# A change to a kernel

A Trainium2 kernel in Tile for eight cores. Each change is traced through the code before it is run; then its result is given, and at the end why.

## The inputs

From the reference program:

~~~python
kernel_name = 'mk_decoder_postln_d1_seqx_r8_066f24'
~~~

The reference program's inputs, by name, type and shape, before any split over the cores:

~~~text
x: bfloat16 [4, 256, 256]
ctx_512: bfloat16 [4, 256, 64]
L0_attn_w_qkv: bfloat16 [768, 256]
L0_attn_b_qkv: bfloat16 [768]
L0_attn_w_out: bfloat16 [256, 256]
L0_attn_b_out: bfloat16 [256]
L0_xattn_W0: bfloat16 [8, 64, 32]
L0_xattn_a_self0: bfloat16 [8, 32]
L0_xattn_a_neigh0: bfloat16 [8, 32]
L0_xattn_b0: bfloat16 [8, 32]
L0_xattn_W1: bfloat16 [8, 256, 32]
L0_xattn_a_self1: bfloat16 [8, 32]
L0_xattn_a_neigh1: bfloat16 [8, 32]
L0_xattn_b1: bfloat16 [8, 32]
L0_ffn_gate_w: bfloat16 [16, 256]
L0_ffn_expert_gate_w: bfloat16 [16, 176, 256]
L0_ffn_expert_up_w: bfloat16 [16, 176, 256]
L0_ffn_expert_down_w: bfloat16 [16, 256, 176]
L0_ffn_shared_gate_w: bfloat16 [704, 256]
L0_ffn_shared_up_w: bfloat16 [704, 256]
L0_ffn_shared_down_w: bfloat16 [256, 704]
L0_ffn_shared_expert_gate_w: bfloat16 [1, 256]
~~~

## The kernel

This version passes the check below. Parts that the changes do not touch are left out, as marked.

~~~python
import numpy as np, ml_dtypes
from concourse import mybir, bass
from concourse.libnrt import PhysicalAddress, logical_to_physical_core_id, get_dma_mask_from_physical
BF = mybir.dt.bfloat16
F32 = mybir.dt.float32
ALU = mybir.AluOpType
ACT = mybir.ActivationFunctionType
AX = mybir.AxisListType
NEG = -1.0e30
def input_shard_spec():
    b = ("core_a", "core_b")
    c = ("core_a", "core_b", "hbm")
# ... lines 13 to 22 left out
def dest(arm, r):
    lg = arm.logical - arm.logical % 8 + r
    ph = logical_to_physical_core_id(lg, arm.node_id_4, trn_type="TRN2")
    pa = PhysicalAddress.from_phys(ph, node_id=arm.node_id_4)
    return pa, get_dma_mask_from_physical(arm.pa.phys, ph)
def tables():
    bf = ml_dtypes.bfloat16
    ident = np.eye(128, dtype=np.float32)
    P = np.arange(128)
# ... lines 32 to 34 left out
    cs = lambda pos: (np.cos(pos[:, None] * freq[None]), np.sin(pos[:, None] * freq[None]))
# ... lines 36 to 38 left out
    ctf = np.concatenate([c0, c1, s0, s1] + dg + [e8], 1).astype(np.float32)
    pt, pf = [], []
    for p in range(2):
        rows = np.concatenate([64 * p + np.arange(64), 128 + 64 * p + np.arange(64)])
# ... lines 43 to 48 left out
def kernel(tc, ins, outs):
    nc = tc.nc
    V, S, P, T, SP = nc.vector, nc.scalar, nc.gpsimd, nc.tensor, nc.sync
    out = outs[0]
    g = lambda n: ins[n]
    ct_np, cf_np, pt_np, pf_np = tables()
    ctab_d = nc.inline_tensor(ct_np, name="ctab_d")
    ctf_d = nc.inline_tensor(cf_np, name="ctf_d")
# ... lines 57 to 69 stand in the diff
        every2 = sb.tile([128, 8, 1024], BF, name="every2")
        h0T = sb.tile([128, 256], BF, name="h0T")
        pair = sb.tile([128, 2, 256], BF, name="pair")
        res = sb.tile([128, 256], BF, name="res")
        every = sb.tile([128, 8, 256], BF, name="every")
        psp = SP.partition_id()
        pv = V.partition_id()
        pvec = V.snap(pv % 2)
        xb = sb.tile([128, 2, 256], BF, name="xb")
        SP.dma_start(out=xb[:], in_=g("x")[0].rearrange("(t p) d -> p t d", p=128))
        ctab = sb.tile([128, 136], BF, name="ctab")
        S.dma_start(out=ctab[:], in_=ctab_d[:, :])
# ... lines 82 to 84 left out
        S.activation(out=dum[:, 0:1], in_=pexp[:], func=ACT.Exp)
        ctf = sb.tile([128, 67], F32, name="ctf")
        S.dma_start(out=ctf[:], in_=ctf_d[:, :])
        wqkv = sb.tile([128, 6, 256], BF, name="wqkv")
        wq_v = g("L0_attn_w_qkv").rearrange("(t p) d -> p t d", p=128)
        SP.dma_start(out=wqkv[:, 2:6, :], in_=wq_v[:, 2:6, :])
        bq = sb.tile([1, 768], BF, name="bq")
        S.dma_start(out=bq[:], in_=g("L0_attn_b_qkv").rearrange("(t f) -> t f", t=1))
# ... lines 93 to 100 stand in the diff
        ptab = sb.tile([128, 384], BF, name="ptab")
        ptf = sb.tile([128, 2, 16], F32, name="ptf")
        SP.dma_start(out=ptf[:].rearrange("p t j -> p (t j)"), in_=ptf_d[bass.ds(psp % 2, 1), :, :].rearrange("a p f -> (a p) f"))
        SP.dma_start(out=ptab[:], in_=ptab_d[bass.ds(psp % 2, 1), :, :].rearrange("a p f -> (a p) f"))
        rows = sb.tile([1, 4, 256], BF, name="rows")
        wg = sb.tile([110, 2, 4, 256], BF, name="wg")
        for i, (ne, ns) in enumerate((("L0_ffn_expert_gate_w", "L0_ffn_shared_gate_w"), ("L0_ffn_expert_up_w", "L0_ffn_shared_up_w"))):
            ev = g(ne).rearrange("e f h -> (e f) h")
            SP.dma_start(out=wg[:, i, 0:3, :], in_=ev[0:330, :].rearrange("(c p) h -> p c h", p=110))
            SP.dma_start(out=wg[0:22, i, 3, :], in_=ev[330:352, :])
            SP.dma_start(out=wg[22:110, i, 3, :], in_=g(ns)[:, :])
        dn = sb.tile([128, 2, 440], BF, name="dn")
        for e in range(2):
            SP.dma_start(out=dn[:, :, e * 176:(e + 1) * 176], in_=g("L0_ffn_expert_down_w")[e].rearrange("(c p) f -> p c f", p=128))
        SP.dma_start(out=dn[:, :, 352:440], in_=g("L0_ffn_shared_down_w").rearrange("(c p) f -> p c f", p=128))
# ... lines 116 to 122 stand in the diff
            SP.dma_start(out=W1[:, c, :, :], in_=g("L0_xattn_W1")[:, c * 128:(c + 1) * 128, :].rearrange("h p o -> p h o"))
        ab1 = sb.tile([128, 2, 256], BF, name="ab1")
        SP.dma_start(out=ab1[:, 0, :], in_=g("L0_xattn_a_self1").rearrange("(t h) o -> t (h o)", t=1).to_broadcast([128, 256]))
        SP.dma_start(out=ab1[:, 1, :], in_=g("L0_xattn_a_neigh1").rearrange("(t h) o -> t (h o)", t=1).to_broadcast([128, 256]))
        gw = sb.tile([17, 256], BF, name="gw")
        SP.dma_start(out=gw[0:16, :], in_=g("L0_ffn_gate_w")[:, :])
        SP.dma_start(out=gw[16:17, :], in_=g("L0_ffn_shared_expert_gate_w")[:, :])
        ident = ctab[:, 0:128]
        dcol = ctab[:, 128:136]
        cosK = ctf[:, 0:32].rearrange("p (c j) -> p c j", c=2)
        sinK = ctf[:, 32:64].rearrange("p (c j) -> p c j", c=2)
        mask_q = ptab[:, 0:256]
        maskT0, maskT1 = ptab[:, 256:320], ptab[:, 320:384]
        def st(shape, dt, name):
            return sb.tile(shape, dt, name=name)
        ones = st([1, 256], BF, "ones")
        scr = st([128, 512], BF, "scr")
        identf = st([128, 128], F32, "identf")
        Ka = st([128, 2, 16, 32], BF, "Ka")
        Qa = st([128, 16, 32], BF, "Qa")
        Va = st([128, 2, 16, 17], BF, "Va")
        PT0 = st([128, 4, 2, 2, 128], BF, "PT0")
        PT1 = st([128, 4, 2, 2, 128], BF, "PT1")
        xT = st([128, 2, 256], BF, "xT")
        xTo = st([128, 2, 2, 64], BF, "xTo")
        wkvT = st([128, 2, 512], BF, "wkvT")
        wqT = st([128, 2, 256], BF, "wqT")
        woT = st([128, 2, 256], BF, "woT")
        KT = st([128, 4, 256], BF, "KT")
        QT = st([128, 4, 128], BF, "QT")
# ... lines 153 to 159 stand in the diff
        pr0 = st([64, 2, 8, 32], F32, "pr0")
        pr1 = st([128, 2, 2, 8, 32], F32, "pr1")
        wtp = [st([(64, 128)[l], l + 1, 4, 32], BF, f"wtp{l}") for l in range(2)]
        wsp = [st([(64, 128)[l], l + 1, 2, 4, 32], BF, f"wsp{l}") for l in range(2)]
        Lt = [st([128, 2, 128], BF, f"Lt{l}") for l in range(2)]
        Rt = [st([128, 256], BF, f"Rt{l}") for l in range(2)]
        R2 = st([128, 256], BF, "R2")
        e0 = st([128, 4, 2, 256], F32, "e0")
        fh = [st([128, 2, 8, 33], BF, f"fh{l}") for l in range(2)]
        fl = [st([128, 2, 8, 32], BF, f"fl{l}") for l in range(2)]
        gwT = st([128, 2, 17], BF, "gwT")
        ctSf = ctS[:].rearrange("f p c r -> f (p c r)")
        Qaf = Qa[:].rearrange("p h j -> p (h j)")
        Qa4 = Qa[:].rearrange("p (t i) j -> p t i j", t=4)
        MM = dict(skip_group_check=True)
        with tc.collective(replica_groups=[list(range(8))], shared_outs=[every1[:], every2[:], pair[:], every[:]], sems=4) as cc, \
                tc.manual_schedule(engines={mybir.EngineType.PE, mybir.EngineType.DVE, mybir.EngineType.Activation, mybir.EngineType.Pool}):
            V.memset(scr[:], 0.25)
            V.memset(ones[:], 1.0)
            V.memset(every[:], 0.0)
            P.memset(Ka[:, :, :, 16:32], 0.0)
# ... lines 181 to 274 stand in the diff
                    for b in range(2):
                        r0 = 32 * (i0 + b)
# ... lines 277 to 290 stand in the diff
                    T.matmul(c0[:, b, :, 0:64], lhsT=ident, rhs=maskT0.unsqueeze(1).to_broadcast([128, 2, 64]), start=True, stop=False, **MM)
                    T.matmul(c1[:, b], lhsT=ident, rhs=maskT1.unsqueeze(1).to_broadcast([128, 2, 64]), start=False, stop=False, **MM)
                for tt in range(2):
                    t = t0 + tt
                    for b in range(2):
                        r0 = 32 * (i0 + b)
                        T.matmul(c0[:, b, tt, :], lhsT=KT[r0:r0 + 32, t, 0:128], rhs=QT2[r0:r0 + 32, t, :], start=False, stop=True, tile_position=(r0, 0), **MM)
                    for b in range(2):
                        r0 = 32 * (i0 + b)
                        T.matmul(c1[:, b, tt, :], lhsT=KT[r0:r0 + 32, t, 128:256], rhs=QT2[r0:r0 + 32, t, 64:128], start=False, stop=True, tile_position=(r0, 0), **MM)
                S.activation(out=PT0[:, q], in_=c0, func=ACT.Exp, scale=0.25)
                S.activation(out=PT1[:, q, :, :, 64:128], in_=c1, func=ACT.Exp, scale=0.25)
            def pvmm(q):
                t0, i0 = 2 * (q // 2), 2 * (q % 2)
                for b in range(2):
                    for tt in range(2):
# ... lines 307 to 383 stand in the diff
            pvmm(3)
            rd = st([128, 16], F32, "rd")
# ... lines 386 to 392 stand in the diff
            oT = st([128, 2, 128], BF, "oT")
# ... lines 394 to 401 stand in the diff
                    stt = st([128, 1, 6], F32, "st" + nm)
                    V.bn_stats(out=stt[:, 0, :], in_=src)
                V.bn_aggr(out=mv[:], in_=stt[:])
                ve = st([128, 1], F32, "ve" + nm)
                V.tensor_scalar(out=ve[:], in0=mv[:, 1:2], scalar1=1e-5, scalar2=k, op0=ALU.add, op1=ALU.mult)
                rs = st([128, 1], F32, "rstd" + nm)
                P.tensor_tensor(out=rs[:], in0=ve[:], in1=pexp[:], op=ALU.pow)
                return mv, rs
# ... lines 410 to 416 stand in the diff
            rs1 = st([128, 1], F32, "rs1")
            nb1 = st([128, 1], F32, "nb1")
# ... lines 419 to 424 stand in the diff
            h1 = st([128, 256], F32, "h1")
            st2 = st([128, 2, 6], F32, "st2")
# ... lines 427 to 449 stand in the diff
                    V.reciprocal(out=rd[:], in_=hp[:, :, 32])
                    num, rdb = hp[:, :, 0:32], rd[:].unsqueeze(2).to_broadcast([128, 4, 32])
                    mn = wk.tile([128, 4, 32], F32, name="mn", tag="mn")
                    V.scalar_tensor_tensor(out=mn[:], in0=num, scalar=0.0, in1=rdb, op0=ALU.min, op1=ALU.mult)
                    ee = wk.tile([128, 4, 32], F32, name="ee", tag="ee")
                    S.activation(out=ee[:], in_=mn[:], func=ACT.Exp)
                    hx = wk.tile([128, 4, 32], F32, name="hx", tag="hx")
                    V.tensor_tensor(out=hx[:], in0=num, in1=rdb, op=ALU.mult)
                    cs = slice(k * 128, (k + 1) * 128)
# ... lines 459 to 467 stand in the diff
                        if k == 1:
                            S.activation(out=dum[:, 1:2], in_=ee[:, 0, 0:1], func=ACT.Silu)
            def fin(z, mx, act):
                zs = wk.tile([128, 2, 256], BF, name="zs", tag="zs")
                if act:
                    nm = wk.tile([128, 1], F32, name="nm", tag="nm")
                    V.tensor_scalar(out=nm[:], in0=mx[:, 1:2], scalar1=-1.0, scalar2=None, op0=ALU.mult)
                    S.activation(out=zs[:, 1, :], in_=z[:, 1, :], func=ACT.Identity, bias=nm[:, 0:1], scale=1.0)
                for j in range(2 - act):
                    V.tensor_scalar(out=zs[:, j, :], in0=z[:, j, :], scalar1=mx[:, j:j + 1], scalar2=None, op0=ALU.subtract)
                return zs
            def zp0(i):
                z = wk.tile([128, 2, 256], BF, name="z", tag="z")
                mx = wk.tile([128, 2], F32, name="mx", tag="mx")
                for j in range(2):
                    V.tensor_tensor_reduce(out=z[:, j, :], in0=e0[:, i, j, :], in1=Ab[:], scale=1.0, scalar=-3e38, op0=ALU.add, op1=ALU.max, accum_out=mx[:, j:j + 1])
                return fin(z, mx, 1 if i in (1, 2) else 0)
            g0 = Gat(0, zp0)
# ... lines 486 to 503 stand in the diff
                ms = [e for e in range(16) if mask >> e & 1]
                pm, sm = sum(1 << e for e in ms[:8]), sum(1 << e for e in ms[8:16])
                paS, _ = dest(arm, me)
# ... lines 507 to 524 stand in the diff
                ps = Wt[i]
                w0 = 32 * ((i + 1) % 4)
                for j in range(2):
                    T.matmul(ps[:, 0, j, :], lhsT=Lt[1][32 * i:32 * i + 32, j, :], rhs=Rt[1][32 * i:32 * i + 32, :], start=(j == 0), stop=True, tile_position=(32 * i, 0), **MM)
                    T.matmul(ps[:, 1, j, :], lhsT=dcol[w0:w0 + 32, 2 * i + j:2 * i + j + 1].to_broadcast([32, 128]), rhs=R2[w0:w0 + 32, :], start=False, stop=True, tile_position=(w0, 0), **MM)
                r = wk.tile([128, 2, 256], F32, name="r", tag="r")
                S.activation(out=r[:], in_=ps[:, 0], func=ACT.Relu, scale=0.8)
                z = wk.tile([128, 2, 256], BF, name="z", tag="z")
                mx = wk.tile([128, 2], F32, name="mx", tag="mx")
# ... lines 534 to 575 stand in the diff
                sls[r] = sl = wk.tile([128, 440], F32, name="sl", tag="sl")
                S.activation(out=sl[:], in_=gus[r][:, 0, 0:440], func=ACT.Silu)
            def Gh(r):
                hids[r] = hid = wk.tile([128, 440], BF, name="hid", tag="hid")
# ... lines 580 to 586 stand in the diff
                S.copy(out=hT[0:110], in_=hps[0:110])
# ... lines 588 to 606 stand in the diff
            V.tensor_scalar(out=dd[:], in0=lp[:, 0:16], scalar1=m8[:, 0:1], scalar2=None, op0=ALU.subtract)
            th = st([128, 17], F32, "th")
# ... lines 609 to 618 stand in the diff
            V.reciprocal(out=den[:], in_=den[:])
            V.scalar_tensor_tensor(out=den[:], in0=th[:, 0:16], scalar=1.0, in1=den[:], op0=ALU.add, op1=ALU.mult)
# ... lines 621 to 629 stand in the diff
            for r in range(8):
                Hh(r)
                if r + 2 < 8:
                    G(r + 2)
# ... lines 634 to 636 left out
                    Gh(r + 2)
            mv, rs = ln_stats(y2[:], "3")
            V.tensor_scalar(out=res[:], in0=y2[:], scalar1=mv[:, 0:1], scalar2=rs[:, 0:1], op0=ALU.subtract, op1=ALU.mult)
            for arm in tc.SwitchCoreId([mybir.EngineType.Pool]):
# ... lines 641 to 652 stand in the diff
~~~

## The check

Each version is built for the chip and then run in the instruction-level simulator with its race detector on. The run must end, and the outputs must be finite and agree with the reference within bounds. A version can fail by a data race, a semaphore race, a deadlock, NaN or inf, wrong values, a read of memory that it has not written, or a refusal by the build. The simulator fills memory that was never written with NaN and refuses most reads of bytes that still belong to an earlier tile. Tile gives a tile its slot at its first write; tiles of one tag take their slots in the order in which the code first writes them, while other ready work may be reordered; a deadlock over slots is found when the kernel is built. The race detector takes semaphore waits and drains, with what follows from them, as order. Queue order serves between TensorE's matmuls and transposes, except in the row-tile case below; on another engine it does not order a compute instruction's write after an earlier compute instruction's read, whatever the distance. It also counts as data races, when nothing orders them, two engines on one PSUM bank and 32-partition quadrant, reads included; two matmuls from different row tiles of one tiling mode into one bank and quadrant; and two Pool instructions in which different Q7 cores both read or both write the same 16 partitions, the cores being counted from each operand's start partition. A wait on an engine's compute instruction covers its earlier compute instructions. Most reads of SBUF or PSUM bytes last written under another tensor's name are refused, padding included.

## Change 1, to the kernel above

~~~diff
--- before.py
+++ after.py
@@ -57,13 +57,11 @@
     ptab_d = nc.inline_tensor(pt_np, name="ptab_d")
     ptf_d = nc.inline_tensor(pf_np, name="ptf_d")
     with tc.sbuf_pool(name="sb", bufs=1) as sb, tc.sbuf_pool(name="wk", bufs=3) as wk, \
-            tc.psum_pool(name="pb", bufs=2) as pb, tc.psum_pool(name="ps", bufs=2) as psd, tc.psum_pool(name="po", bufs=1) as po:
-        def big(dt=F32, shape=(128, 1024)):
-            return pb.tile(list(shape), dt, name="big", tag="big")
-        def om(tag, dt=F32, shape=(128, 512)):
-            return po.tile(list(shape), dt, name="om" + tag, tag=tag)
-        def sd(dt=F32, shape=(128, 512)):
-            return psd.tile(list(shape), dt, name="sd", tag="sd")
+            tc.psum_pool(name="pp", bufs=1) as pp:
+        cnt = [0]
+        def pt(bank, shape, dt=F32):
+            cnt[0] += 1
+            return pp.tile(list(shape), dt, name=f"p{cnt[0]}b{bank}", offset=2048 * bank)
         mine1 = sb.tile([128, 1760], BF, name="mine1")
         every1 = sb.tile([128, 8, 1760], BF, name="every1")
         mine2 = sb.tile([128, 1024], BF, name="mine2")
@@ -93,8 +91,9 @@
         SP.dma_start(out=wqkv[:, 0:2, :], in_=wq_v[:, 0:2, :])
         ctxb = sb.tile([128, 2, 64], BF, name="ctxb")
         S.dma_start(out=ctxb[:], in_=g("ctx_512")[0].rearrange("(t p) d -> p t d", p=128))
-        W0 = sb.tile([64, 8, 32], BF, name="W0")
-        P.dma_start(out=W0[:], in_=g("L0_xattn_W0").rearrange("h f o -> f h o"))
+        W0 = sb.tile([65, 8, 32], BF, name="W0")
+        P.dma_start(out=W0[0:64], in_=g("L0_xattn_W0").rearrange("h f o -> f h o"))
+        S.dma_start(out=W0[64:65], in_=g("L0_xattn_b0").rearrange("(t h) o -> t h o", t=1))
         ab0 = sb.tile([64, 2, 256], BF, name="ab0")
         P.dma_start(out=ab0[:, 0, :], in_=g("L0_xattn_a_self0").rearrange("(t h) o -> t (h o)", t=1).to_broadcast([64, 256]))
         P.dma_start(out=ab0[:, 1, :], in_=g("L0_xattn_a_neigh0").rearrange("(t h) o -> t (h o)", t=1).to_broadcast([64, 256]))
@@ -116,7 +115,6 @@
         wout = sb.tile([128, 2, 256], BF, name="wout")
         SP.dma_start(out=wout[:], in_=g("L0_attn_w_out").rearrange("(t p) d -> p t d", p=128))
         SP.dma_start(out=rows[:, 1, :], in_=g("L0_attn_b_out").rearrange("(t f) -> t f", t=1))
-        SP.dma_start(out=rows[:, 2, :], in_=g("L0_xattn_b0").rearrange("(t h) o -> t (h o)", t=1))
         SP.dma_start(out=rows[:, 3, :], in_=g("L0_xattn_b1").rearrange("(t h) o -> t (h o)", t=1))
         W1 = sb.tile([128, 2, 8, 32], BF, name="W1")
         for c in range(2):
@@ -153,7 +151,7 @@
         QT2 = st([128, 4, 128], BF, "QT2")
         kt = [st([128, 2, 16, 8, 2], F32, f"kt{i}") for i in range(2)]
         qt = [st([128, 16, 8, 2], F32, f"qt{i}") for i in range(2)]
-        ctS = st([64, 2, 2, 64], BF, "ctS")
+        ctS = st([65, 2, 2, 64], BF, "ctS")
         cto = st([64, 128], BF, "cto")
         wst0 = st([64, 2, 8], BF, "wst0")
         wst1 = st([128, 2, 2, 8], BF, "wst1")
@@ -181,94 +179,132 @@
             P.memset(Ka[:, :, :, 16:17], 1.0)
             P.memset(Qa[:, :, 16:32], 0.0)
             P.memset(Va[:, :, :, 16:17], 1.0)
-            def warm(n, c=512):
-                ps = sd()
+            def warm(n, bank, c=512):
+                ps = pt(bank, (128, 512))
                 for _ in range(n):
                     T.matmul(ps[:, 0:c], lhsT=scr[:, 0:128], rhs=scr[:, 0:c], start=True, stop=True, **MM)
-            warm(5)
-            xTp = big(BF, (128, 2, 256))
+            warm(5, 7)
+            V.memset(ctS[64:65], 1.0)
+            xTp = pt(0, (128, 2, 256), BF)
             for k in range(2):
                 for t in range(2):
                     T.transpose(xTp[:, k, t * 128:(t + 1) * 128], xb[:, t, k * 128:(k + 1) * 128], ident)
             V.tensor_copy(out=xT[:], in_=xTp[:])
-            wps = big(BF, (128, 2, 512))
-            for k in range(2):
+            V.tensor_copy(out=xTo[:], in_=xT[:].rearrange("p k (c q) -> p k c q", c=2)[:, :, :, bass.ds(pvec * 64, 64)])
+            for k in range(2):
+                wps = pt(1 + k, (128, 512), BF)
                 for t in range(4):
-                    T.transpose(wps[:, k, t * 128:(t + 1) * 128], wqkv[:, 2 + t, k * 128:(k + 1) * 128], ident)
-                    if t == 3 and k == 0:
-                        S.copy(out=wkvT[:, 0], in_=wps[:, 0])
-            V.tensor_copy(out=xTo[:], in_=xT[:].rearrange("p k (c q) -> p k c q", c=2)[:, :, :, bass.ds(pvec * 64, 64)])
-            V.tensor_copy(out=wkvT[:, 1], in_=wps[:, 1])
-            wqp = om("m", BF, (128, 2, 256))
+                    T.transpose(wps[:, t * 128:(t + 1) * 128], wqkv[:, 2 + t, k * 128:(k + 1) * 128], ident)
+                if k == 0:
+                    S.copy(out=wkvT[:, 0], in_=wps[:])
+                else:
+                    V.tensor_copy(out=wkvT[:, 1], in_=wps[:])
+            wqp = pt(3, (128, 2, 256), BF)
             for k in range(2):
                 for t in range(2):
                     T.transpose(wqp[:, k, t * 128:(t + 1) * 128], wqkv[:, t, k * 128:(k + 1) * 128], ident)
             S.copy(out=wqT[:], in_=wqp[:])
-            cps = sd(BF, (64, 256))
+            cps = pt(4, (64, 256), BF)
             for t in range(2):
                 T.transpose(cps[:, t * 128:(t + 1) * 128], ctxb[:, t, :], ident)
-            V.tensor_copy(out=ctS[:].rearrange("f p c r -> f c p r"), in_=cps[:].rearrange("f (c p r) -> f c p r", c=2, p=2))
-            V.tensor_copy(out=cto[:], in_=ctSf[:, bass.ds(pvec * 128, 128)])
-            kv = big(F32, (128, 2, 512))
+            V.tensor_copy(out=ctS[0:64].rearrange("f p c r -> f c p r"), in_=cps[:].rearrange("f (c p r) -> f c p r", c=2, p=2))
+            V.tensor_copy(out=cto[:], in_=ctSf[0:64, bass.ds(pvec * 128, 128)])
+            kv = [pt(5 + c, (128, 512)) for c in range(2)]
             for c in range(2):
+                T.matmul(kv[c][:], lhsT=ones[:, 0:128], rhs=bq[:, 256:768], start=True, stop=False)
                 for k in range(2):
-                    T.matmul(kv[:, c, :], lhsT=xT[:, k, c * 128:(c + 1) * 128], rhs=wkvT[:, k, :], start=(k == 0), stop=False)
-                T.matmul(kv[:, c, :], lhsT=ones[:, 0:128], rhs=bq[:, 256:768], start=False, stop=True)
-            qp = om("o", F32, (128, 256))
-            for k in range(2):
-                T.matmul(qp[:], lhsT=xTo[:, k, :, :].rearrange("p c r -> p (c r)"), rhs=wqT[:, k, :], start=(k == 0), stop=False)
-            T.matmul(qp[:], lhsT=ones[:, 0:128], rhs=bq[:, 0:256], start=False, stop=True)
-            P.tensor_tensor(out=pr0[:], in0=W0[:].unsqueeze(1).to_broadcast([64, 2, 8, 32]), in1=ab0[:].rearrange("f t (h o) -> f t h o", o=32), op=ALU.mult)
+                    T.matmul(kv[c][:], lhsT=xT[:, k, c * 128:(c + 1) * 128], rhs=wkvT[:, k, :], start=False, stop=(k == 1))
+            qp = pt(0, (128, 256))
+            T.matmul(qp[:], lhsT=ones[:, 0:128], rhs=bq[:, 0:256], start=True, stop=False)
+            for k in range(2):
+                T.matmul(qp[:], lhsT=xTo[:, k, :, :].rearrange("p c r -> p (c r)"), rhs=wqT[:, k, :], start=False, stop=(k == 1))
+            P.tensor_tensor(out=pr0[:], in0=W0[0:64].unsqueeze(1).to_broadcast([64, 2, 8, 32]), in1=ab0[:].rearrange("f t (h o) -> f t h o", o=32), op=ALU.mult)
             with nc.allow_low_precision("attention vectors as bf16 matmul operands"):
                 V.tensor_reduce(out=wst0[:], in_=pr0[:], axis=AX.X, op=ALU.add)
             P.memset(wtp[0][:], 0.0)
             P.memset(wsp[0][:], 0.0)
             P.tensor_copy(out=wtp[0][:, 0, :, 0:8], in_=wst0[:, 1, :].unsqueeze(1).to_broadcast([64, 4, 8]))
             P.tensor_copy(out=wsp[0][:, 0, :, :, 8], in_=wst0[:, 0, :].rearrange("f (i g) -> f g i", g=2))
-            def ffw(i, k):
-                ps = sd(BF, (128, 440))
+            for l in range(2):
+                P.memset(fh[l][:, :, :, 32:33], 1.0)
+            def ffw(i, k, bank):
+                ps = pt(bank, (128, 440), BF)
                 for c in range(4):
                     T.transpose(ps[:, c * 110:(c + 1) * 110], wg[:, i, c, k * 128:(k + 1) * 128], ident[0:110, 0:110])
                 S.copy(out=mine1[:, (i * 2 + k) * 440:(i * 2 + k + 1) * 440], in_=ps[:])
+            def prepL(l, rhs_k, bank):
+                ps = pt(bank, (128, 2, 128))
+                for gg in range(2):
+                    for k in range(l + 1):
+                        T.matmul(ps[:, gg, :], lhsT=wsp[l][:, k, gg].rearrange("f i r -> f (i r)"), rhs=rhs_k(k), start=(gg == 0 and k == 0), stop=True, **MM)
+                def fin():
+                    for gg in range(2):
+                        V.tensor_scalar(out=Lt[l][:, gg, :], in0=ps[:, gg, :], scalar1=ctf[:, 64 + gg:65 + gg], scalar2=None, op0=ALU.add)
+                return fin
+            def prepR(l, rhs_k, bank):
+                ps = pt(bank, (128, 256))
+                for k in range(l + 1):
+                    T.matmul(ps[:], lhsT=wtp[l][:, k].rearrange("f i r -> f (i r)"), rhs=rhs_k(k), start=(k == 0), stop=(k == l))
+                def fin():
+                    if l == 1:
+                        S.activation(out=R2[:], in_=ps[:], func=ACT.Copy, scale=0.2)
+                    V.tensor_scalar(out=Rt[l][:], in0=ps[:], scalar1=ctf[:, 66:67], scalar2=None, op0=ALU.add)
+                return fin
+            def e0pair(i, bank):
+                ps = pt(bank, (128, 2, 256))
+                for gg in range(2):
+                    T.matmul(ps[:, gg, :], lhsT=Lt[0][32 * i:32 * i + 32, gg, :], rhs=Rt[0][32 * i:32 * i + 32, :], start=(gg == 0), stop=True, tile_position=(32 * i, 0), **MM)
+                r = wk.tile([128, 2, 256], F32, name="r", tag="r")
+                S.activation(out=r[:], in_=ps[:], func=ACT.Relu, scale=0.8)
+                return lambda: V.scalar_tensor_tensor(out=e0[:, i], in0=ps[:], scalar=0.2, in1=r[:], op0=ALU.mult, op1=ALU.add)
+            def featsplit(l, ps):
+                pv_ = ps[:].rearrange("p s (h o) -> p s h o", o=32)
+                S.copy(out=fh[l][:, :, :, 0:32], in_=pv_)
+                return lambda: V.tensor_tensor(out=fl[l][:], in0=pv_, in1=fh[l][:, :, :, 0:32], op=ALU.subtract)
+            pl0 = prepL(0, lambda k: cto[:], 7)
+            pr0f = prepR(0, lambda k: ctSf[0:64], 1)
+            f0p = pt(2, (128, 2, 256))
+            for sl_ in range(2):
+                T.matmul(f0p[:, sl_, :], lhsT=ctSf[:, sl_ * 128:(sl_ + 1) * 128], rhs=W0[:].rearrange("f h o -> f (h o)"), start=(sl_ == 0), stop=True, **MM)
+            f0b = featsplit(0, f0p)
             def rope_mul(dst, src, tb):
                 V.tensor_tensor(out=dst.rearrange("p h d w -> p h (d w)"), in0=src.rearrange("p (h j) -> p h j", j=16), in1=tb.unsqueeze(1).to_broadcast([128, 16, 16]), op=ALU.mult)
             def rope_add(eng, dst, a, b):
                 eng.tensor_tensor(out=dst[:, :, 0:8], in0=a[:, :, :, 0], in1=b[:, :, :, 1], op=ALU.subtract)
                 eng.tensor_tensor(out=dst[:, :, 8:16], in0=b[:, :, :, 0], in1=a[:, :, :, 1], op=ALU.add)
-            rope_mul(kt[0][:, 0], kv[:, 0, 0:256], cosK[:, 0, :])
-            rope_mul(kt[1][:, 0], kv[:, 0, 0:256], sinK[:, 0, :])
+            rope_mul(kt[0][:, 0], kv[0][:, 0:256], cosK[:, 0, :])
+            rope_mul(kt[1][:, 0], kv[0][:, 0:256], sinK[:, 0, :])
             rope_add(P, Ka[:, 0], kt[0][:, 0], kt[1][:, 0])
-            rope_mul(kt[0][:, 1], kv[:, 1, 0:256], cosK[:, 1, :])
-            rope_mul(kt[1][:, 1], kv[:, 1, 0:256], sinK[:, 1, :])
+            rope_mul(kt[0][:, 1], kv[1][:, 0:256], cosK[:, 1, :])
+            rope_mul(kt[1][:, 1], kv[1][:, 0:256], sinK[:, 1, :])
             rope_add(V, Ka[:, 1], kt[0][:, 1], kt[1][:, 1])
             rope_mul(qt[0][:], qp[:], ptf[:, 0, :])
             rope_mul(qt[1][:], qp[:], ptf[:, 1, :])
             rope_add(V, Qa[:], qt[0][:], qt[1][:])
-            ffw(0, 0)
-            ffw(0, 1)
-            S.copy(out=Va[:, :, :, 0:16], in_=kv[:, :, 256:512].rearrange("p t (h d) -> p t h d", d=16))
-            ffw(1, 0)
-            ktp = om("m", BF, (128, 4, 256))
+            for c in range(2):
+                S.copy(out=Va[:, c, :, 0:16], in_=kv[c][:, 256:512].rearrange("p (h d) -> p h d", d=16))
+            ffw(0, 0, 3)
+            ktp = pt(4, (128, 4, 256), BF)
             for c in range(2):
                 for t in range(4):
                     T.transpose(ktp[:, t, c * 128:(c + 1) * 128], Ka[:, c].rearrange("p h j -> p (h j)")[:, t * 128:(t + 1) * 128], ident)
-            qtp = om("o", BF, (128, 4, 128))
+            qtp = pt(5, (128, 4, 128), BF)
             for t in range(4):
                 T.transpose(qtp[:, t, :], Qaf[:, t * 128:(t + 1) * 128], ident)
             V.tensor_copy(out=KT[:, 0:2], in_=ktp[:, 0:2])
             S.copy(out=QT[:], in_=qtp[:])
             S.copy(out=KT[:, 2:4], in_=ktp[:, 2:4])
+            pl0()
+            pr0f()
+            P.memset(mine2[96:128, :], 0.0)
             P.memset(PT1[:, :, :, :, 0:64], 0.0)
-            P.memset(mine2[96:128, :], 0.0)
             for t in range(2):
                 P.tensor_tensor(out=pr1[:, t], in0=W1[:], in1=ab1[:, t, :].rearrange("f (h o) -> f h o", o=32).unsqueeze(1).to_broadcast([128, 2, 8, 32]), op=ALU.mult)
             P.memset(wtp[1][:], 0.0)
             P.memset(wsp[1][:], 0.0)
-            for l in range(2):
-                P.memset(fh[l][:, :, :, 32:33], 1.0)
-            def pass1(q):
+            def pass1(q, bank):
                 t0, i0 = 2 * (q // 2), 2 * (q % 2)
-                ps = big(F32, (128, 2, 2, 256))
+                ps = pt(bank, (128, 2, 2, 256))
                 for b in range(2):
                     T.matmul(ps[:, b], lhsT=ident, rhs=mask_q.unsqueeze(1).to_broadcast([128, 2, 256]), start=True, stop=False, **MM)
                 for tt in range(2):
@@ -277,14 +313,14 @@
                         T.matmul(ps[:, b, tt, :], lhsT=QT[r0:r0 + 32, t0 + tt, :], rhs=KT[r0:r0 + 32, t0 + tt, :], start=False, stop=True, tile_position=(r0, 0), **MM)
                 with nc.allow_low_precision("softmax max rounded to bf16"):
                     V.tensor_reduce(out=Qa4[:, t0:t0 + 2, i0:i0 + 2, 16].rearrange("p t i -> p i t"), in_=ps[:], axis=AX.X, op=ALU.max, negate=True)
-            def requeue(t0):
-                ps = om("m", BF, (128, 2, 128))
+            def requeue(t0, bank):
+                ps = pt(bank, (128, 2, 128), BF)
                 for t in range(2):
                     T.transpose(ps[:, t, :], Qaf[:, (t0 + t) * 128:(t0 + t + 1) * 128], ident)
                 S.copy(out=QT2[:, t0:t0 + 2], in_=ps[:])
-            def pass2(q):
+            def pass2(q, bank):
                 t0, i0 = 2 * (q // 2), 2 * (q % 2)
-                ps = big(F32, (128, 2, 512))
+                ps = pt(bank, (128, 2, 512))
                 c0 = ps[:, :, 0:256].rearrange("p b (t n) -> p b t n", t=2)
                 c1 = ps[:, :, 256:384].rearrange("p b (t n) -> p b t n", t=2)
                 for b in range(2):
@@ -307,77 +343,42 @@
                         h = 4 * (t0 + tt) + i0 + b
                         T.matmul(op[:, h, :], lhsT=PT0[:, q, b, tt, :], rhs=Va[:, 0, h, :], start=(h == 0), stop=False, **MM)
                         T.matmul(op[:, h, :], lhsT=PT1[:, q, b, tt, :], rhs=Va[:, 1, h, :], start=False, stop=True, **MM)
-            def prepL(l, rhs_k):
-                ps = sd(F32, (128, 2, 128))
-                for gg in range(2):
-                    for k in range(l + 1):
-                        T.matmul(ps[:, gg, :], lhsT=wsp[l][:, k, gg].rearrange("f i r -> f (i r)"), rhs=rhs_k(k), start=(gg == 0 and k == 0), stop=True, **MM)
-                for gg in range(2):
-                    V.tensor_scalar(out=Lt[l][:, gg, :], in0=ps[:, gg, :], scalar1=ctf[:, 64 + gg:65 + gg], scalar2=None, op0=ALU.add)
-            def prepR(l, rhs_k):
-                ps = sd(F32, (128, 256))
-                for k in range(l + 1):
-                    T.matmul(ps[:], lhsT=wtp[l][:, k].rearrange("f i r -> f (i r)"), rhs=rhs_k(k), start=(k == 0), stop=(k == l))
-                V.tensor_scalar(out=Rt[l][:], in0=ps[:], scalar1=ctf[:, 66:67], scalar2=None, op0=ALU.add)
-                if l == 1:
-                    S.activation(out=R2[:], in_=ps[:], func=ACT.Copy, scale=0.2)
-            def e0pair(i):
-                ps = sd(F32, (128, 2, 256))
-                for gg in range(2):
-                    T.matmul(ps[:, gg, :], lhsT=Lt[0][32 * i:32 * i + 32, gg, :], rhs=Rt[0][32 * i:32 * i + 32, :], start=(gg == 0), stop=True, tile_position=(32 * i, 0), **MM)
-                r = wk.tile([128, 2, 256], F32, name="r", tag="r")
-                S.activation(out=r[:], in_=ps[:], func=ACT.Relu, scale=0.8)
-                return lambda: V.scalar_tensor_tensor(out=e0[:, i], in0=ps[:], scalar=0.2, in1=r[:], op0=ALU.mult, op1=ALU.add)
-            def featmm(l, lhs, rhs, brow):
-                ps = sd(F32, (128, 2, 256))
-                for s in range(2):
-                    for k in range(l + 1):
-                        T.matmul(ps[:, s, :], lhsT=lhs(s, k), rhs=rhs(k), start=(s == 0 and k == 0), stop=False, **MM)
-                    T.matmul(ps[:, s, :], lhsT=ones[:, 0:128], rhs=brow, start=False, stop=True, **MM)
-                pv_ = ps[:].rearrange("p s (h o) -> p s h o", o=32)
-                S.copy(out=fh[l][:, :, :, 0:32], in_=pv_)
-                return lambda: V.tensor_tensor(out=fl[l][:], in0=pv_, in1=fh[l][:, :, :, 0:32], op=ALU.subtract)
-            pass1(0)
-            pass1(1)
-            ffw(1, 1)
-            prepL(0, lambda k: cto[:])
-            prepR(0, lambda k: ctSf)
-            requeue(0)
-            pass1(2)
-            with nc.allow_low_precision("attention vectors as bf16 matmul operands"):
-                for t in range(2):
-                    V.tensor_reduce(out=wst1[:, t], in_=pr1[:, t], axis=AX.X, op=ALU.add)
-            P.tensor_copy(out=wsp[1][:, :, :, :, 8], in_=wst1[:, 0].rearrange("f k (i g) -> f k g i", g=2))
-            P.tensor_copy(out=wtp[1][:, :, :, 0:8], in_=wst1[:, 1].unsqueeze(2).to_broadcast([128, 2, 4, 8]))
-            pass2(0)
-            dps = sd(BF, (128, 4, 256))
+            pass1(0, 0)
+            pass1(1, 2)
+            ffw(0, 1, 5)
+            f0b()
+            ffw(1, 0, 6)
+            pass1(2, 0)
+            ffw(1, 1, 4)
+            requeue(0, 7)
+            dps = pt(5, (128, 4, 256), BF)
             for c in range(4):
                 for k in range(2):
                     T.transpose(dps[0:110, c, k * 128:(k + 1) * 128], dn[:, k, c * 110:(c + 1) * 110], ident)
             S.copy(out=mine2[0:110, :], in_=dps[0:110].rearrange("p c d -> p (c d)"))
             cc.remote_dma_broadcast_einops(every1[:], mine1[:], remote_sem=cc.sems[0], repeat="R p f -> S p R f")
             cc.remote_dma_broadcast_einops(every2[:], mine2[:], remote_sem=cc.sems[1], repeat="R p f -> S p R f")
-            pass1(3)
-            e0a = e0pair(0)
-            pass2(1)
-            requeue(2)
-            e0a()
-            op = po.tile([128, 16, 17], F32, name="op", tag="o")
+            pass1(3, 2)
+            pass2(0, 4)
+            requeue(2, 7)
+            pass2(1, 0)
+            op = pt(6, (128, 16, 17))
             pvmm(0)
-            e0a = e0pair(1)
-            pass2(2)
+            pass2(2, 4)
             pvmm(1)
-            e0a()
-            e0a = e0pair(2)
-            pass2(3)
-            e0a()
-            wops = sd(BF, (128, 2, 256))
+            e00 = e0pair(0, 2)
+            pass2(3, 0)
+            e01 = e0pair(1, 3)
+            e00()
+            pvmm(2)
+            wops = pt(7, (128, 2, 256), BF)
             for k in range(2):
                 for t in range(2):
                     T.transpose(wops[:, k, t * 128:(t + 1) * 128], wout[:, t, k * 128:(k + 1) * 128], ident)
+            e01()
             S.copy(out=woT[:], in_=wops[:])
-            pvmm(2)
-            y = om("m", F32, (128, 256))
+            e02 = e0pair(2, 4)
+            y = pt(5, (128, 256))
             for k in range(2):
                 T.matmul(y[:, k * 128:(k + 1) * 128], lhsT=xTo[:, k].rearrange("p c r -> p (c r)"), rhs=ident, start=(k == 0), stop=False, **MM)
             T.matmul(y[:], lhsT=ones[:, 0:128], rhs=rows[:, 1, :], start=False, stop=False, **MM)
@@ -386,7 +387,7 @@
             V.reciprocal(out=rd[:], in_=op[:, :, 16])
             ob = st([128, 16, 16], BF, "ob")
             V.tensor_tensor(out=ob[:], in0=op[:, :, 0:16], in1=rd[:].unsqueeze(2).to_broadcast([128, 16, 16]), op=ALU.mult)
-            ops_ = big(BF, (128, 2, 128))
+            ops_ = pt(0, (128, 2, 128), BF)
             obf = ob[:].rearrange("p h d -> p (h d)")
             for k in range(2):
                 T.transpose(ops_[:, k, :], obf[:, k * 128:(k + 1) * 128], ident)
@@ -394,8 +395,8 @@
             V.tensor_copy(out=oT[:], in_=ops_[:])
             for k in range(2):
                 T.matmul(y[:], lhsT=oT[:, k, :], rhs=woT[:, k, :], start=False, stop=(k == 1), **MM)
-            e0a = e0pair(3)
-            f0b = featmm(0, lambda s, k: ctSf[:, s * 128:(s + 1) * 128], lambda k: W0[:].rearrange("f h o -> f (h o)"), rows[:, 2, :])
+            e02()
+            e03 = e0pair(3, 3)
             def ln_stats(src, nm, k=1.0, stt=None):
                 mv = st([128, 2], F32, "mv" + nm)
                 if stt is None:
@@ -410,7 +411,9 @@
             mv, mrs = ln_stats(y[:], "1", 1e-20)
             ymx = st([128, 1], F32, "ymx")
             V.tensor_reduce(out=ymx[:], in_=y[:], axis=AX.X, op=ALU.max)
-            e0a()
+            with nc.allow_low_precision("attention vectors as bf16 matmul operands"):
+                V.tensor_reduce(out=wst1[:, 0], in_=pr1[:, 0], axis=AX.X, op=ALU.add)
+            P.tensor_copy(out=wsp[1][:, :, :, :, 8], in_=wst1[:, 0].rearrange("f k (i g) -> f k g i", g=2))
             Ab = st([128, 256], BF, "Ab")
             V.tensor_scalar(out=Ab[:].rearrange("n (p c r) -> n c p r", p=2, c=2), in0=y[:].rearrange("n (c p r) -> n c p r", c=2, p=2),
                             scalar1=ymx[:, 0:1], scalar2=mrs[:, 0:1], op0=ALU.subtract, op1=ALU.mult)
@@ -419,6 +422,7 @@
             P.tensor_scalar(out=rs1[:], in0=mrs[:], scalar1=1e-10, scalar2=None, op0=ALU.mult)
             P.tensor_tensor(out=nb1[:], in0=mv[:, 0:1], in1=rs1[:], op=ALU.mult)
             P.tensor_scalar(out=nb1[:], in0=nb1[:], scalar1=-1.0, scalar2=None, op0=ALU.mult)
+            e03()
             x1 = st([128, 256], F32, "x1")
             S.activation(out=x1[:], in_=y[:], func=ACT.Identity, bias=nb1[:, 0:1], scale=rs1[:, 0:1])
             h0 = st([128, 256], BF, "h0")
@@ -427,23 +431,32 @@
             class Gat:
                 def __init__(self, l, zpair):
                     self.l, self.zpair, self.z, self.a = l, zpair, {}, {}
-                    self.hp = [om("om"[k], F32, (128, 4, 33)) for k in range(2)]
+                    self.hp = [None, None]
+                    self.hb = ((6, 5), (7, 6))[l]
+                    self.zb = ((0, 1), (4, 5))[l]
                 def A(self, i):
                     self.z[i] = self.zpair(i)
                 def B(self, i):
-                    ps = sd(F32, (128, 2, 2, 128))
+                    ps = pt(self.zb[i % 2], (128, 2, 2, 128))
                     for j in range(2):
                         for s in range(2):
                             T.matmul(ps[:, j, s, :], lhsT=self.z[i][:, j, s * 128:(s + 1) * 128], rhs=ident, start=(j == 0 and s == 0), stop=True, **MM)
                     self.a[i] = wk.tile([128, 2, 2, 128], BF, name="aT", tag="aT")
                     S.activation(out=self.a[i][:], in_=ps[:], func=ACT.Exp)
                 def C(self, i):
+                    if i % 2 == 0:
+                        self.hp[i // 2] = pt(self.hb[i // 2], (128, 4, 33))
                     hp, l = self.hp[i // 2], self.l
                     for j in range(2):
                         h = 2 * i + j
                         for s in range(2):
                             T.matmul(hp[:, h % 4, :], lhsT=self.a[i][:, j, s, :], rhs=fh[l][:, s, h, :], start=(i % 2 == 0 and j == 0 and s == 0), stop=False, **MM)
                             T.matmul(hp[:, h % 4, 0:32], lhsT=self.a[i][:, j, s, :], rhs=fl[l][:, s, h, :], start=False, stop=True, **MM)
+                def X(self, k):
+                    cs = slice(k * 128, (k + 1) * 128)
+                    ps = pt((7, 4)[k], (128, 128), BF)
+                    T.transpose(ps[:], h0[:, cs], ident)
+                    V.tensor_copy(out=h0T[:, cs], in_=ps[:])
                 def E(self, k):
                     hp, l = self.hp[k], self.l
                     rd = wk.tile([128, 4], F32, name="rdt", tag="rdt")
@@ -459,9 +472,7 @@
                     dst = (h0, h1)[l][:, cs]
                     V.scalar_tensor_tensor(out=dst.rearrange("p (h o) -> p h o", o=32), in0=ee[:], scalar=-1.0, in1=hx[:], op0=ALU.add, op1=ALU.max)
                     if l == 0:
-                        ps = sd(BF, (128, 128))
-                        T.transpose(ps[:], h0[:, cs], ident)
-                        V.tensor_copy(out=h0T[:, cs], in_=ps[:])
+                        pass
                     else:
                         V.tensor_tensor(out=h1[:, cs], in0=h1[:, cs], in1=x1[:, cs], op=ALU.add)
                         V.bn_stats(out=st2[:, k, :], in_=h1[:, cs])
@@ -486,18 +497,32 @@
             g0.A(0)
             g0.A(1)
             g0.B(0)
-            f0b()
             g0.A(2)
             g0.B(1)
             g0.C(0)
             g0.A(3)
             g0.B(2)
             g0.C(1)
+            g0.B(3)
             g0.E(0)
-            g0.B(3)
             g0.C(2)
+            g0.X(0)
+            with nc.allow_low_precision("attention vectors as bf16 matmul operands"):
+                V.tensor_reduce(out=wst1[:, 1], in_=pr1[:, 1], axis=AX.X, op=ALU.add)
+            P.tensor_copy(out=wtp[1][:, :, :, 0:8], in_=wst1[:, 1].unsqueeze(2).to_broadcast([128, 2, 4, 8]))
             g0.C(3)
+            rps = pt(3, (128, 2, 32), BF)
+            for k in range(2):
+                T.transpose(rps[:, k, 0:17], gw[:, k * 128:(k + 1) * 128], ident[0:17, 0:17])
+            S.copy(out=gwT[:], in_=rps[:, :, 0:17])
+            S.copy(out=identf[:].rearrange("p (e q) -> p e q", e=8), in_=ident.rearrange("p (q e) -> p e q", e=8))
+            Wt = {}
+            def Wpre(i):
+                Wt[i] = pt((0, 2)[i % 2], (128, 2, 2, 256))
+                T.matmul(Wt[i][:, 1], lhsT=ident, rhs=Ab[:].unsqueeze(1).to_broadcast([128, 2, 256]), start=True, stop=False, **MM)
             g0.E(1)
+            Wpre(0)
+            g0.X(1)
             for arm in tc.SwitchCoreId([mybir.EngineType.Pool]):
                 me = arm.logical % 8
                 pa, mask = dest(arm, me ^ 1)
@@ -507,18 +532,14 @@
                 cc.remote_dma_fused([
                     bass.RemoteDMATransfer(dma_engine_mask=m_, srcs=[h0T[:]], dsts=[bass.Dst(pair[:, me % 2, :], rid=a_.rid, pnc=a_.pnc, write_sem=cc.sems[2].sem)], alu_op=bass.HOSTGEN_ALU_COPY)
                     for m_, a_ in ((pm, pa), (sm, paS))])
-            prepL(1, lambda k: h0T[:, k * 128:(k + 1) * 128])
+            pl1 = prepL(1, lambda k: h0T[:, k * 128:(k + 1) * 128], 7)
             W1f = lambda k: W1[:, k].rearrange("f h o -> f (h o)")
             prv = pair[:].rearrange("f s (k n) -> f s k n", k=2)
-            V.tensor_copy(out=identf[:], in_=ident)
-            rps = sd(BF, (128, 2, 32))
-            for k in range(2):
-                T.transpose(rps[:, k, 0:17], gw[:, k * 128:(k + 1) * 128], ident[0:17, 0:17])
-            V.tensor_copy(out=gwT[:], in_=rps[:, :, 0:17])
-            Wt = {}
-            def Wpre(i):
-                Wt[i] = big(F32, (128, 2, 2, 256))
-                T.matmul(Wt[i][:, 1], lhsT=ident, rhs=Ab[:].unsqueeze(1).to_broadcast([128, 2, 256]), start=True, stop=False, **MM)
+            pl1()
+            Wpre(1)
+            f1p = pt(6, (128, 2, 256))
+            for s in range(2):
+                T.matmul(f1p[:, s, :], lhsT=ones[:, 0:128], rhs=rows[:, 3, :], start=(s == 0), stop=False, **MM)
             def zp1(i):
                 if i not in Wt:
                     Wpre(i)
@@ -534,42 +555,47 @@
                 for j in range(2):
                     V.tensor_tensor_reduce(out=z[:, j, :], in0=ps[:, 1, j, :], in1=r[:, j, :], scale=1.0, scalar=-3e38, op0=ALU.add, op1=ALU.max, accum_out=mx[:, j:j + 1])
                 return fin(z, mx, 0)
-            Wpre(0)
-            Wpre(1)
             cc.wait_inc(cc.sems[2], 16, acquire=[pair[:]])
-            prepR(1, lambda k: prv[:, :, k, :])
+            prepR(1, lambda k: prv[:, :, k, :], 4)()
             g1 = Gat(1, zp1)
             g1.A(0)
             g1.A(1)
-            f1b = featmm(1, lambda s, k: prv[:, s, k, :], W1f, rows[:, 3, :])
+            for s in range(2):
+                for k in range(2):
+                    T.matmul(f1p[:, s, :], lhsT=prv[:, s, k, :], rhs=W1f(k), start=False, stop=(k == 1), **MM)
             g1.B(0)
+            f1b = featsplit(1, f1p)
+            g1.A(2)
             f1b()
-            g1.A(2)
             g1.B(1)
             g1.C(0)
             g1.A(3)
             g1.B(2)
             g1.C(1)
+            g1.B(3)
             g1.E(0)
-            g1.B(3)
             g1.C(2)
             g1.C(3)
             g1.E(1)
             mv, rs = ln_stats(None, "2", stt=st2)
             x2 = st([128, 256], F32, "x2")
             V.tensor_scalar(out=x2[:], in0=h1[:], scalar1=mv[:, 0:1], scalar2=rs[:, 0:1], op0=ALU.subtract, op1=ALU.mult)
-            warm(6)
-            xps = sd(F32, (128, 2, 128))
-            for k in range(2):
-                T.transpose(xps[:, k, :], x2[:, k * 128:(k + 1) * 128], identf[:])
+            warm(7, 1)
+            xps = pt(0, (128, 2, 128))
+            for k in range(2):
+                T.matmul(xps[:, k, :], lhsT=x2[:, k * 128:(k + 1) * 128], rhs=identf[:], start=(k == 0), stop=True, **MM)
             x2T = st([128, 2, 128], BF, "x2T")
             S.copy(out=x2T[:], in_=xps[:])
             x2l = st([128, 2, 128], BF, "x2l")
             V.tensor_tensor(out=x2l[:], in0=xps[:], in1=x2T[:], op=ALU.subtract)
             gus, sls, hids, hts = {}, {}, {}, {}
-            def G(r):
-                gus[r] = gu = big(F32, (128, 2, 512))
+            def G(r, part=3):
+                if part & 1:
+                    gus[r] = pt((2, 4)[r % 2], (128, 2, 512))
+                gu = gus[r]
                 for i in range(2):
+                    if not part >> i & 1:
+                        continue
                     for k in range(2):
                         T.matmul(gu[:, i, 0:440], lhsT=x2T[:, k, :], rhs=every1[:, r, (i * 2 + k) * 440:(i * 2 + k + 1) * 440], start=(k == 0), stop=(k == 1))
             def Gs(r):
@@ -580,7 +606,7 @@
                 for a, b, e in ((0, 176, 2 * r), (176, 352, 2 * r + 1), (352, 440, 16)):
                     V.scalar_tensor_tensor(out=hid[:, a:b], in0=gus[r][:, 1, a:b], scalar=wm[:, e:e + 1], in1=sls[r][:, a:b], op0=ALU.mult, op1=ALU.mult)
             def Hh(r):
-                hps = sd(BF, (128, 4, 128))
+                hps = pt(r % 2, (128, 4, 128), BF)
                 for c in range(4):
                     T.transpose(hps[0:110, c, :], hids[r][:, c * 110:(c + 1) * 110], ident)
                 hts[r] = hT = wk.tile([128, 4, 128], BF, name="hT", tag="hT")
@@ -588,19 +614,21 @@
             def D(r):
                 for c in range(4):
                     T.matmul(y2[:], lhsT=hts[r][0:110, c, :], rhs=every2[0:110, r, c * 256:(c + 1) * 256], start=False, stop=(r == 7 and c == 3), **MM)
-            lp = om("m", F32, (128, 17))
+            lp = pt(6, (128, 17))
             for k in range(2):
                 T.matmul(lp[:], lhsT=x2T[:, k, :], rhs=gwT[:, k, :], start=(k == 0), stop=False)
-            for k in range(2):
-                T.matmul(lp[:], lhsT=x2l[:, k, :], rhs=gwT[:, k, :], start=False, stop=(k == 1))
             cc.wait_inc(cc.sems[0], 16, acquire=[every1[:]])
             cc.wait_inc(cc.sems[1], 16, acquire=[every2[:]])
-            G(0)
-            y2 = po.tile([128, 256], F32, name="y2", tag="o")
+            G(0, 1)
+            for k in range(2):
+                T.matmul(lp[:], lhsT=x2l[:, k, :], rhs=gwT[:, k, :], start=False, stop=(k == 1))
+            G(0, 2)
+            y2 = pt(7, (128, 256))
             for k in range(2):
                 T.matmul(y2[:, k * 128:(k + 1) * 128], lhsT=x2T[:, k, :], rhs=ident, start=(k == 0), stop=False, **MM)
                 T.matmul(y2[:, k * 128:(k + 1) * 128], lhsT=x2l[:, k, :], rhs=ident, start=False, stop=False, **MM)
             G(1)
+            warm(5, 0)
             m8 = st([128, 8], F32, "m8")
             V.max(out=m8[:], in_=lp[:, 0:16])
             dd = st([128, 16], F32, "dd")
@@ -609,10 +637,10 @@
             S.activation(out=th[:, 0:16], in_=dd[:], func=ACT.Tanh, scale=0.5)
             S.activation(out=th[:, 16:17], in_=lp[:, 16:17], func=ACT.Tanh, scale=0.5)
             Gs(0)
+            V.memset(m8[:, 4:8], 3e38)
+            rep = st([128, 16], F32, "rep")
             lg = st([128, 16], F32, "lg")
             V.tensor_copy(out=lg[:], in_=lp[:, 0:16])
-            V.memset(m8[:, 4:8], 3e38)
-            rep = st([128, 16], F32, "rep")
             V.match_replace(out=rep[:], in_to_replace=m8[:], in_values=lg[:], imm_value=-3e38)
             den = st([128, 16], F32, "den")
             V.tensor_scalar(out=den[:], in0=th[:, 0:16], scalar1=-1.0, scalar2=1.0, op0=ALU.mult, op1=ALU.add)
@@ -621,9 +649,9 @@
             wm = st([128, 17], F32, "wm")
             ws = st([128, 1], F32, "ws")
             V.scalar_tensor_tensor(out=wm[:, 0:16], in0=rep[:], scalar=-2e38, in1=den[:], op0=ALU.is_le, op1=ALU.mult, accum_out=ws[:])
+            V.tensor_scalar(out=wm[:, 16:17], in0=th[:, 16:17], scalar1=0.5, scalar2=0.5, op0=ALU.mult, op1=ALU.add)
             V.reciprocal(out=ws[:], in_=ws[:])
             V.tensor_scalar(out=wm[:, 0:16], in0=wm[:, 0:16], scalar1=ws[:, 0:1], scalar2=None, op0=ALU.mult)
-            V.tensor_scalar(out=wm[:, 16:17], in0=th[:, 16:17], scalar1=0.5, scalar2=0.5, op0=ALU.mult, op1=ALU.add)
             Gh(0)
             Gs(1)
             Gh(1)
@@ -641,12 +669,12 @@
                 me = arm.logical % 8
                 pa, mask = dest(arm, 0)
                 ms = [e for e in range(16) if mask >> e & 1]
-                pm = sum(1 << e for e in ms[:8])
-                cc.remote_dma(every[:, me, :], res[:], remote_sem=cc.sems[3], pid=pa.pnc, routing_id=pa.rid, dma_engine_mask=pm)
+                base = (me % 2) * 64 + (me // 2) * 16
+                cc.remote_dma_fused([
+                    bass.RemoteDMATransfer(dma_engine_mask=1 << ms[e], srcs=[res[16 * e:16 * e + 16, :]], dsts=[bass.Dst(every[base:base + 16, e, :], rid=pa.rid, pnc=pa.pnc, write_sem=cc.sems[3].sem)], alu_op=bass.HOSTGEN_ALU_COPY)
+                    for e in range(8)])
                 if me == 0:
                     cc.wait_inc(cc.sems[3], 64, acquire=[every[:]])
-        ov = out.rearrange("b (c p r) d -> c r b p d", c=2, p=2)
-        ev = every[:].rearrange("r (b p) d -> r p b d", p=2)
-        for c in range(2):
-            for p in range(2):
-                (SP, S)[p].dma_start(out=ov[c, :, :, p, :], in_=ev[c * 64:(c + 1) * 64, p])
+        ov = out.rearrange("b (c p r e) d -> p (b c) r (e d)", c=2, p=2, e=8)
+        SP.dma_start(out=ov[0], in_=every[0:64].rearrange("q e d -> q (e d)"))
+        S.dma_start(out=ov[1], in_=every[64:128].rearrange("q e d -> q (e d)"))
~~~

### Trace

1. Hunks in order.
- Pools: big/om/sd give way to one pool `pp` with `offset=2048 * bank`, every tile a new name.
- `W0`, `ctS` grow to 65 partitions; b0 becomes row 64 of W0; `rows[:, 2]` is no longer loaded.
- Projections move to fixed banks 0-6; biases go first; `prepL`, `prepR`, `featsplit` return closures; `f0p` sits in bank 2.
- pass1, pass2, requeue, ffw take banks; `f0b()` is called among them.
- Layer 0 tail: e0pair banks 2, 3, 4, 3; y bank 5; `wst1` reduces move later.
- Gat: hp and z banks by layer; the transpose becomes `X`.
- Gather section: rps, a permuted `identf`, Wpre, f1p bank 6, prepR bank 4.
- FFN: banks 0-7, the `xps` matmul, split `G`, extra warm, reordered small ops.
- Output: eight fused transfers per core, two output DMAs.

2. Pools. Is any byte range shared by two live tiles? Each `pt` names its bytes, so a tile's first write has to follow the last access of every earlier tile on those bytes. Each bank is walked below in code order. The engines listed in `tc.manual_schedule(engines={PE, DVE, Activation, Pool})` are taken to keep the order of the code.

3. W0 and ctS. Who writes row 64? `S.dma_start(out=W0[64:65]...)` writes [1, 8, 32], and `V.memset(ctS[64:65], 1.0)` writes the ones. The copy into `ctS[0:64]` fills the rest. `f0p` contracts 65 rows of `ctSf` with 65 rows of W0, so b0 is added once. `cto` reads `ctSf[0:64]`, pr0 reads `W0[0:64]`, and prepR(0) gets `ctSf[0:64]`. The shapes agree. `rows[:, 2]` has no reader left in the printed lines.

4. Opening banks. warm is in 7; xTp 0; wps 1 and 2; wqp 3; cps 4; kv 5 and 6; qp 0 after `V.tensor_copy(out=xT[:]...)`. pl0 takes 7, pr0f 1 after the wkvT copy, f0p 2 after the second wkvT copy. ffw(0,0,3) follows `S.copy(out=wqT...)`. ktp (4*256*2 = 2048 bytes) takes 4 after cps is read. qtp takes 5 after the ropes and the Va copy of kv[0]. Nothing overlaps so far. Three tiles remain to be read by closures: pl0 (7), pr0f (1), f0p (2).

5. Which closures run before their banks are reused? `pl0()` and `pr0f()` are called after the KT copies. Then `pass1(0, 0)` creates (128,2,2,256) F32, 4096 bytes, banks 0 and 1. qp was last read by the ropes and pr0f's tile by `pr0f()`. That trip is clean.

6. Next comes `pass1(1, 2)`: offset 4096, 4096 bytes, banks 2 and 3. Is bank 2 free? Its holder is `f0p = pt(2, (128, 2, 256))`, 2048 bytes, the whole bank. featsplit issued `S.copy(out=fh[l][:, :, :, 0:32], in_=pv_)`, one reader. The other reader is in the returned closure: `V.tensor_tensor(out=fl[l][:], in0=pv_, in1=fh...)`. The code calls it here:
`pass1(0, 0)`, `pass1(1, 2)`, `ffw(0, 1, 5)`, `f0b()`.
So f0p's last access comes after the first write of a tile on its bytes.

7. Following that through. The first write of the pass1(1) tile, the mask matmul on `ps[:, 0]`, needs f0p released, and the release depends on all of f0p's accessors, the fl subtraction included. On VectorE, pass1(1)'s `V.tensor_reduce(... in_=ps[:] ...)` stands before that subtraction. The reduce needs the matmuls, the matmuls need the release, the release needs the subtraction, and the subtraction stands behind the reduce in the DVE order. That is a cycle. Had the new tile taken the bytes without waiting, fl would read bytes last written under another name; the slot wait comes first.

8. Can reordering open the cycle? The DVE and PE are both named in the manual schedule, and the Trainium skill describes VectorE's queue as strict FIFO. Moving the subtraction ahead would need free scheduling on DVE, which the printed `with` line takes away.

9. Later banks. ffw(0,1,5) follows the QT copy; ffw(1,0,6) follows the kv[1] reads; pass1(2,0) follows the reduce of pass1(0); ffw(1,1,4) follows KT; requeue(0,7) follows `pl0()`; dps is in 5 after ffw. pass1(3,2), pass2(0,4), pass2(1,0), pass2(2,4), pass2(3,0) each follow the preceding readers. e0pair(0,2) is in 2 after pass1(3), e01 in 3, wops in 7, e02 in 4 after pass2(2), y in 5, and e03 in 3 after `e01()`. These closures all run before reuse; f0b is the exception.

10. Gather banks. For layer 0, z uses 0 and 1, hp uses 6 then 5. hp[1] is first written in C(2), after `x1`'s read of y. X uses 7 and 4 after wops and e02. Wpre(0) takes 0 and 1 after B(3)'s Exp. pl1 takes 7 after X(0). f1p takes 6 after E(0), and `f1b()` precedes C(2), which puts hp[1] there. The FFN banks follow the same way: xps 0, gu 2 and 4, lp 6, y2 7, hps 0 and 1.

11. Permutation and output. `identf[p, e*16+q] = ident[p, q*8+e]`, so x2T column 16e+q is token 8q+e. Core me sends rows 16e..16e+15 to `every[base:base+16, e, :]`, with base = 64*(me%2) + 16*(me//2). For me=0 base is 0; me=3, 80; me=7, 112. Row q = 8c+r becomes position c*128+p*64+8r+e, which the `ov` view states. Eight single-engine transfers per core over eight cores still pair with the wait for 64. One doubt: `ov[0]` is [8, 8, 2048] while its source is [64, 2048]. The element counts agree; whether the builder takes unequal shapes is not shown.

12. Bias first: kv, qp and f1p open with `start=True` on the bias, and f1p's second half uses `start=(s == 0)` false onto cleared bits, so it overwrites and later adds. This agrees with the zero-region rule of the Trainium skill's PSUM page.

13. Weighing. The f0p cycle needs no particular timing and is met early, while the order and slots are built. The DMA shape doubt is weaker and rests on unseen builder behaviour. A foreign-bytes read is the second form of the same fault. The forecast is a deadlock over bank 2 between pass1(1) and f0b.

Verdict before the run: it deadlocks (chance of passing: 7 in 100).

### Result

The version deadlocked.

~~~text
concourse.bass_interp.DeadlockException: Deadlock detected!
Tile p17b2_340 (needed by I-341, InstMatmult from kernel.py::309) is waiting for a slot of tag 'offset=4096 bytes=4096 bufs=1 align_bytes=32' of pool 'pp' (bufs=1); live tiles on the bytes of that tag's free slots: p12b2_282.
If tiles on the same bytes must be live at the same time, give one of them other bytes, for example with offset= or a larger ring window.
Core 0, ins I-342, InstMatmult from kernel.py::309 deadlocked waiting for instruction I-341, InstMatmult from kernel.py::309 to start in instruction I-342
Core 0, ins I-343, InstMatmult from kernel.py::313 deadlocked waiting for instruction I-342, InstMatmult from kernel.py::309 to start in instruction I-343
Core 0, ins I-343, InstMatmult from kernel.py::313 deadlocked waiting for instruction I-341, InstMatmult from kernel.py::309 to start in instruction I-343
Core 0, ins I-344, InstMatmult from kernel.py::313 deadlocked waiting for instruction I-343, InstMatmult from kernel.py::313 to start in instruction I-344
Core 0, ins I-345, InstMatmult from kernel.py::313 deadlocked waiting for instruction I-344, InstMatmult from kernel.py::313 to start in instruction I-345
Core 0, ins I-345, InstMatmult from kernel.py::313 deadlocked waiting for instruction I-343, InstMatmult from kernels/tile_own_4
~~~

## Trying a fix

Steps 6 and 7 found this fault: `p17b2_340`, refused at `offset=4096`, is the tile of `pass1(1, 2)`, and the live `p12b2_282` is `f0p`. Its last reader, issued by `f0b()`, has to stand before `pass1(1, 2)`, which keeps every bank as the change chose it.

~~~diff
--- before.py
+++ after.py
@@ -345,7 +345,7 @@
                         T.matmul(op[:, h, :], lhsT=PT1[:, q, b, tt, :], rhs=Va[:, 1, h, :], start=False, stop=True, **MM)
             pass1(0, 0)
+            f0b()
             pass1(1, 2)
             ffw(0, 1, 5)
-            f0b()
             ffw(1, 0, 6)
             pass1(2, 0)
~~~

With the subtraction ahead of the reduce of `pass1(1, 2)` on VectorE, it needs only `f0p` and the earlier ScalarE copy into `fh`, so bank 2 is released. Recounting the later banks, through 4 and 5 of layer 1 and 6 of `f1p`, finds each last reader before its reuse. What remains is a race or wrong values that the deadlock hid, in the permuted `identf` or the fused output sends; the index and count arithmetic agrees for both. Chance of passing: 84 in 100.

The patched version passed the check.

The run confirms that moving `f0b()` ahead of `pass1(1, 2)` clears the deadlock; the patched version was not run on a chip. It cures the fault for the check and keeps every bank. It gives up the subtraction's later place on VectorE. The patch puts the call between `pass1(0, 0)` and `pass1(1, 2)`; that is early enough, since banks 0 and 1 do not touch `f0p`. "Refused" is inexact: the message says "is waiting for a slot".

## Why change 1 failed

The deciding rule is that a tile on bytes already in use waits until every accessor of the earlier tile is done. It comes from the message and the description of Tile. The order that makes this wait a cycle comes from the code, under `tc.manual_schedule`.

Before the change, the layer 0 features sat in tag "sd" with `bufs=2`. Between `featmm(0, ...)` and `f0b()` only `g0.B(0)` took an sd tile, and the other slot, last read by `e0a()`, served it.

On a chip. The build stops while the instructions are being ordered, so no program exists and nothing reaches a chip.

The trace in hindsight. Steps 6 and 7 decided the case. Step 2's "are taken to keep the order of the code" and step 8's reading of the `with` line were assumptions about the builder; the deadlock fits them. Step 11's doubt over `ov[0]` as [8, 8, 2048] against a [64, 2048] source is settled for build and simulator: the patched version keeps those lines and passed. The banks of steps 9 and 10 were likewise built and run in it without complaint.

To carry over. When pool rings are replaced by fixed PSUM offsets, list for each tile its last reader, including readers inside returned closures, and find the next tile on any of the same bytes, counting both banks of a 4096-byte tile. Where engines keep the order of the code, the reader must not stand behind an instruction that directly or indirectly needs that next tile. Calling the reader before the next tile's first write is the simple way to ensure this.
